# A change to a kernel

A Trainium2 kernel in Tile. Each change is traced through the code before it is run; then its result is given, and at the end why.

## The reference

~~~python
import numpy as np
import jax
import jax.numpy as jnp
def _softmax(x, axis=-1):
    return jax.nn.softmax(x, axis=axis)
def _gelu(x):
    return jax.nn.gelu(x, approximate=True)
def _silu(x):
    return jax.nn.silu(x)
def _sigmoid(x):
    return jax.nn.sigmoid(x)
def _layernorm(x, axis=-1, eps=1e-5):
    m = jnp.mean(x, axis=axis, keepdims=True)
    v = jnp.var(x, axis=axis, keepdims=True)
    return (x - m) / jnp.sqrt(v + eps)
def _scatter_add(tgt, idx, src, axis=0):
    return tgt.at[idx].add(src)
def _segment_sum(src, seg, n):
    return jax.ops.segment_sum(src, seg, n)
kernel_name = 'mk_conv_preact_d1_conv_nchw256_345500'
def setup_inputs(seed: int = 0):
    np.random.seed(seed)
    _w = jnp.asarray
    def _rec_inputs():
        import jax
        import jax.numpy as jnp
        _gk = jax.random.key(seed)
        x = -0.0005153 + 1.001 * jax.random.normal(jax.random.fold_in(_gk, 1), (16, 256, 28, 28), jnp.float32)
        return x
    x = _rec_inputs()
    def _L0_conv_setup():
        import jax, jax.numpy as jnp
        import numpy as np
        EPS = 1e-05
        def amm_conv3x3(x, centroids, w_sub, stride=1):
            B = x.shape[0]
            C, k, s = centroids.shape
            patches = jax.lax.conv_general_dilated_patches(x, (3, 3), (stride, stride), 'SAME')
            Ho, Wo = (patches.shape[2], patches.shape[3])
            p = patches.reshape(B, C, s, Ho * Wo).transpose(0, 3, 1, 2)
            d = jnp.sum(p * p, axis=-1)[..., None] - 2.0 * jnp.einsum('bncs,cks->bnck', p, centroids) + jnp.sum(centroids * centroids, axis=-1)[None, None]
            attn = jax.nn.softmax(-d, axis=-1)
            lut = jnp.einsum('cks,cso->cko', centroids, w_sub)
            out = jnp.einsum('bnck,cko->bno', attn, lut)
            return out.transpose(0, 2, 1).reshape(B, -1, Ho, Wo)
        def bn_inference(x, gamma, beta, mean, var):
            inv = gamma * jax.lax.rsqrt(var + EPS)
            return x * inv[None, :, None, None] + (beta - mean * inv)[None, :, None, None]
        def se_layer(x, w1, b1, w2, b2):
            s = jnp.mean(x, axis=(2, 3))
            s = jax.nn.relu(s @ w1 + b1)
            s = jax.nn.sigmoid(s @ w2 + b2)
            return x * s[:, :, None, None]
        key = jax.random.key(seed)
        ks = jax.random.split(key, 8)
        B, C, H, W = (16, 256, 28, 28)
        k, s, red = (16, 9, 16)
        return {'x': jax.random.normal(ks[0], (B, C, H, W), jnp.float32), 'centroids1': jax.random.normal(ks[1], (C, k, s), jnp.float32), 'wsub1': jax.random.normal(ks[2], (C, s, C), jnp.float32) * 0.05, 'bn1_gamma': jnp.ones((C,), jnp.float32), 'bn1_beta': jnp.zeros((C,), jnp.float32), 'bn1_mean': jax.random.normal(ks[3], (C,), jnp.float32), 'bn1_var': jax.random.uniform(ks[4], (C,), jnp.float32), 'centroids2': jax.random.normal(ks[5], (C, k, s), jnp.float32), 'wsub2': jax.random.normal(ks[6], (C, s, C), jnp.float32) * 0.05, 'bn2_gamma': jnp.ones((C,), jnp.float32), 'bn2_beta': jnp.zeros((C,), jnp.float32), 'bn2_mean': jax.random.normal(jax.random.fold_in(key, 10), (C,), jnp.float32), 'bn2_var': jax.random.uniform(jax.random.fold_in(key, 11), (C,), jnp.float32), 'se_w1': jax.random.normal(ks[7], (C, C // red), jnp.float32) * 0.1, 'se_b1': jnp.zeros((C // red,), jnp.float32), 'se_w2': jax.random.normal(jax.random.fold_in(key, 12), (C // red, C), jnp.float32) * 0.1, 'se_b2': jnp.zeros((C,), jnp.float32)}
    _L0_conv_all = _L0_conv_setup()
    _L0_conv_in = {k: v for k, v in _L0_conv_all.items() if k in ('centroids1', 'wsub1', 'bn1_gamma', 'bn1_beta', 'bn1_mean', 'bn1_var', 'centroids2', 'wsub2', 'bn2_gamma', 'bn2_beta', 'bn2_mean', 'bn2_var', 'se_w1', 'se_b1', 'se_w2', 'se_b2', )}
    del _L0_conv_all
    return {
        "x": x,
        "L0_conv_centroids1": _L0_conv_in["centroids1"],
        "L0_conv_wsub1": _L0_conv_in["wsub1"],
        "L0_conv_bn1_gamma": _L0_conv_in["bn1_gamma"],
        "L0_conv_bn1_beta": _L0_conv_in["bn1_beta"],
        "L0_conv_bn1_mean": _L0_conv_in["bn1_mean"],
        "L0_conv_bn1_var": _L0_conv_in["bn1_var"],
        "L0_conv_centroids2": _L0_conv_in["centroids2"],
        "L0_conv_wsub2": _L0_conv_in["wsub2"],
        "L0_conv_bn2_gamma": _L0_conv_in["bn2_gamma"],
        "L0_conv_bn2_beta": _L0_conv_in["bn2_beta"],
        "L0_conv_bn2_mean": _L0_conv_in["bn2_mean"],
        "L0_conv_bn2_var": _L0_conv_in["bn2_var"],
        "L0_conv_se_w1": _L0_conv_in["se_w1"],
        "L0_conv_se_b1": _L0_conv_in["se_b1"],
        "L0_conv_se_w2": _L0_conv_in["se_w2"],
        "L0_conv_se_b2": _L0_conv_in["se_b2"],
    }
def reference(x, L0_conv_centroids1, L0_conv_wsub1, L0_conv_bn1_gamma, L0_conv_bn1_beta, L0_conv_bn1_mean, L0_conv_bn1_var, L0_conv_centroids2, L0_conv_wsub2, L0_conv_bn2_gamma, L0_conv_bn2_beta, L0_conv_bn2_mean, L0_conv_bn2_var, L0_conv_se_w1, L0_conv_se_b1, L0_conv_se_w2, L0_conv_se_b2):
    import jax
    import jax.numpy as jnp
    def _L0_conv_ref(x, centroids1, wsub1, bn1_gamma, bn1_beta, bn1_mean, bn1_var, centroids2, wsub2, bn2_gamma, bn2_beta, bn2_mean, bn2_var, se_w1, se_b1, se_w2, se_b2):
        import jax, jax.numpy as jnp
        import numpy as np
        EPS = 1e-05
        def amm_conv3x3(x, centroids, w_sub, stride=1):
            B = x.shape[0]
            C, k, s = centroids.shape
            patches = jax.lax.conv_general_dilated_patches(x, (3, 3), (stride, stride), 'SAME')
            Ho, Wo = (patches.shape[2], patches.shape[3])
            p = patches.reshape(B, C, s, Ho * Wo).transpose(0, 3, 1, 2)
            d = jnp.sum(p * p, axis=-1)[..., None] - 2.0 * jnp.einsum('bncs,cks->bnck', p, centroids) + jnp.sum(centroids * centroids, axis=-1)[None, None]
            attn = jax.nn.softmax(-d, axis=-1)
            lut = jnp.einsum('cks,cso->cko', centroids, w_sub)
            out = jnp.einsum('bnck,cko->bno', attn, lut)
            return out.transpose(0, 2, 1).reshape(B, -1, Ho, Wo)
        def bn_inference(x, gamma, beta, mean, var):
            inv = gamma * jax.lax.rsqrt(var + EPS)
            return x * inv[None, :, None, None] + (beta - mean * inv)[None, :, None, None]
        def se_layer(x, w1, b1, w2, b2):
            s = jnp.mean(x, axis=(2, 3))
            s = jax.nn.relu(s @ w1 + b1)
            s = jax.nn.sigmoid(s @ w2 + b2)
            return x * s[:, :, None, None]
        out = amm_conv3x3(x, centroids1, wsub1, stride=1)
        out = jax.nn.relu(bn_inference(out, bn1_gamma, bn1_beta, bn1_mean, bn1_var))
        out = amm_conv3x3(out, centroids2, wsub2, stride=1)
        out = bn_inference(out, bn2_gamma, bn2_beta, bn2_mean, bn2_var)
        out = se_layer(out, se_w1, se_b1, se_w2, se_b2)
        return jax.nn.relu(out + x)
    def _gn(v, G=32, eps=1e-5):
        B_, C_, H_, W_ = v.shape
        g = v.reshape(B_, G, C_ // G, H_, W_)
        m = jnp.mean(g, axis=(2, 3, 4), keepdims=True)
        s = jnp.var(g, axis=(2, 3, 4), keepdims=True)
        return ((g - m) / jnp.sqrt(s + eps)).reshape(v.shape)
    def _ln_c(v, eps=1e-6):
        m = jnp.mean(v, axis=1, keepdims=True)
        s = jnp.var(v, axis=1, keepdims=True)
        return (v - m) / jnp.sqrt(s + eps)
    def _ln_t(v, eps=1e-5):
        m = jnp.mean(v, axis=-1, keepdims=True)
        s = jnp.var(v, axis=-1, keepdims=True)
        return (v - m) / jnp.sqrt(s + eps)
    def _to_tokens(v):
        B_, C_, H_, W_ = v.shape
        return v.reshape(B_, C_, H_ * W_).transpose(0, 2, 1)
    def _from_tokens(t, like):
        B_, C_, H_, W_ = like.shape
        return t.transpose(0, 2, 1).reshape(B_, C_, H_, W_)
    x = x + _L0_conv_ref(_gn(x), L0_conv_centroids1, L0_conv_wsub1, L0_conv_bn1_gamma, L0_conv_bn1_beta, L0_conv_bn1_mean, L0_conv_bn1_var, L0_conv_centroids2, L0_conv_wsub2, L0_conv_bn2_gamma, L0_conv_bn2_beta, L0_conv_bn2_mean, L0_conv_bn2_var, L0_conv_se_w1, L0_conv_se_b1, L0_conv_se_w2, L0_conv_se_b2)
    return x
~~~

## The kernel

This version passes the check below. Lines that stand in the diff are not repeated here, as marked.

~~~python
from contextlib import ExitStack
# ... lines 2 to 105 stand in the diff
        nc.vector.tensor_mul(sc, sc, ga)
# ... lines 107 to 158 stand in the diff
        for k in range(NB):
            for i in range(2):
                nc.vector.bn_stats(st[:, k, i, :], xs[b][:, k, i * (HW // 2) : (i + 1) * (HW // 2)])
            nc.vector.bn_aggr(mv[:, k, :], st[:, k])
# ... lines 163 to 201 stand in the diff
                nc.tensor.matmul(
                    ps[0:RED], lhsT=w1_sb[:, k, :], rhs=ysum[:, k, i : i + 1],
                    start=(n == 0), stop=(n == 2 * NB - 1),
                )
                n += 1
        hid = small.tile([RED, 1], F32, name="se_hid")
        nc.scalar.activation(hid, ps[0:RED], AF.Relu, bias=b1_sb, scale=1.0 / HW)
# ... lines 209 to 219 stand in the diff
            nc.scalar.activation(
                gt[:, k : k + 1], ps[:, k : k + 1], AF.Exp, bias=nb2_sb[:, k : k + 1], scale=-1.0
# ... lines 222 to 403 stand in the diff
~~~

## The check

Each version is built for the chip and then run in the instruction-level simulator with its race detector on. The run must end, and the outputs must be finite and agree with the reference within bounds. A version can fail by a data race, a semaphore race, a deadlock, NaN or inf, wrong values, a read of memory that it has not written, or a refusal by the build. The simulator fills memory that was never written with NaN and refuses most reads of bytes that still belong to an earlier tile. Tile gives a tile its slot at its first write; tiles of one tag take their slots in the order in which the code first writes them, while other ready work may be reordered; a deadlock over slots is found when the kernel is built. The race detector takes semaphore waits and drains, with what follows from them, as order. Queue order serves between TensorE's matmuls and transposes, except in the row-tile case below; on another engine it does not order a compute instruction's write after an earlier compute instruction's read, whatever the distance. It also counts as data races, when nothing orders them, two engines on one PSUM bank and 32-partition quadrant, reads included; two matmuls from different row tiles of one tiling mode into one bank and quadrant; and two Pool instructions in which different Q7 cores both read or both write the same 16 partitions, the cores being counted from each operand's start partition. A wait on an engine's compute instruction covers its earlier compute instructions. Most reads of SBUF or PSUM bytes last written under another tensor's name are refused, padding included.

## Change 1, to the kernel above

~~~diff
--- before.py
+++ after.py
@@ -2,104 +2,129 @@
 import concourse.bass as bass
 import concourse.tile as tile
 from concourse import mybir
-from concourse.masks import make_identity, make_block_diagonal
+from concourse.masks import make_block_diagonal
 from concourse._compat import with_exitstack
 F32 = mybir.dt.float32
 AF = mybir.ActivationFunctionType
 ALU = mybir.AluOpType
 AX = mybir.AxisListType
 PSUM = bass.MemoryType.PSUM
+DRAM = bass.MemoryType.DRAM
 P = 128
 H = W = 28
 HW = H * W
-WP = W + 2
-NPAD = WP * WP + 4
-RUN = H * WP
+NPAD = (H + 2) * W
 K = 16
-S = 9
-J = 8
-KR = 1 + J * S
-ROWS = 4
-PT = ROWS * W
-PP = ROWS * WP
-HALVES = ((0, 4), (4, 3))
-NPB = 4
+NCH = 3
+NRT = 88
+NT = NRT // 4
+NG = NT // 2
+CPAD = NRT * NCH
 GN_EPS = 1e-5
 BN_EPS = 1e-5
+PROW = [(v, 8) for v in range(7)] + [(24, 1), (27, 1)]
+ONE = 30
+MROW = (7, 15, 23)
+NROW = [r for r in range(32) if r % 8 != 7][:27]
+PXT = ((0, 384, 0, 384), (384, 400, 368, 416))
+UNITS = ((0, 2), (2, 2), (4, 2), (6, 2), (8, 2), (10, 1))
+def prow(j, s):
+    base, step = PROW[j * 3 + s % 3]
+    return base + step * (s // 3)
 @with_exitstack
 def kernel_body(
     ctx: ExitStack,
     tc: tile.TileContext,
     x: bass.AP,
-    cent1: bass.AP,
-    wsub1: bass.AP,
-    g1: bass.AP,
-    be1: bass.AP,
-    mu1: bass.AP,
-    va1: bass.AP,
-    cent2: bass.AP,
-    wsub2: bass.AP,
-    g2: bass.AP,
-    be2: bass.AP,
-    mu2: bass.AP,
-    va2: bass.AP,
+    wd1: bass.AP,
+    cw1: bass.AP,
+    ws1: bass.AP,
+    wd2: bass.AP,
+    cw2: bass.AP,
+    ws2: bass.AP,
+    nhalf: bass.AP,
+    mones: bass.AP,
+    vec: bass.AP,
     se_w1: bass.AP,
     se_b1: bass.AP,
     se_w2: bass.AP,
-    se_b2: bass.AP,
     out: bass.AP,
 ):
     nc = tc.nc
     B, C, _ = x.shape
     NB = C // P
-    NQ = C // 32
-    G = 4 * NQ
     RED = se_w1.shape[1]
-    NPAIR = 16
     const = ctx.enter_context(tc.tile_pool(name="const", bufs=1))
+    dram = ctx.enter_context(tc.tile_pool(name="dram", bufs=1, space=DRAM))
+    drot = ctx.enter_context(tc.tile_pool(name="drot", bufs=3, space=DRAM))
     small = ctx.enter_context(tc.tile_pool(name="small", bufs=3))
-    p_lg = ctx.enter_context(tc.tile_pool(name="p_lg", bufs=2, space=PSUM))
-    p_tp = ctx.enter_context(tc.tile_pool(name="p_tp", bufs=2, space=PSUM))
     p_acc = ctx.enter_context(tc.tile_pool(name="p_acc", bufs=1, space=PSUM))
-    def psum_small(n):
-        t = p_tp.tile([P, 512], F32, tag="tp", name="ps")
-        return t[:, :n]
-    ident = const.tile([P, P], F32, name="ident")
-    make_identity(nc, ident)
+    p_ring = ctx.enter_context(tc.tile_pool(name="p_ring", bufs=6, space=PSUM))
     gmat = const.tile([P, P], F32, name="gmat")
     make_block_diagonal(nc, gmat, 8)
+    ctx.enter_context(tc.manual_schedule())
+    def bank(name):
+        return p_ring.tile([P, 512], F32, tag="ps", name=name)
+    def view(t, off, dims):
+        return bass.AP(t.tensor, t.offset + off, [list(d) for d in dims])
+    DX = CPAD * NPAD
+    d_home = [dram.tile([3 * CPAD, NPAD], F32, name=f"home{i}") for i in range(2)]
+    d_pat = [dram.tile([NRT * 32, HW], F32, name=f"pat{i}") for i in range(3)]
+    d_zero = dram.tile([2, NPAD], F32, name="zero")
+    zo = const.tile([2, NPAD], F32, name="zo")
+    nc.vector.memset(zo, 1.0)
+    nc.vector.memset(zo[0:1], 0.0)
+    xpool = ctx.enter_context(tc.tile_pool(name="xpool", bufs=2))
+    def load_x(b):
+        t = xpool.tile([P, NB, HW], F32, tag="xt", name="xt")
+        nc.sync.dma_start(t, x[b].rearrange("(b p) n -> p b n", p=P))
+        xs[b] = t
+    xs = {}
+    load_x(0)
+    nc.sync.dma_start(d_zero, zo)
+    def zeros(dims):
+        return view(d_zero, 0, dims)
+    with nc.allow_non_contiguous_dma(reason="borders, once"):
+        for t in d_home:
+            nc.scalar.dma_start(view(t, 0, [[NPAD, 3 * CPAD], [29 * W, 2], [1, W]]), zeros([[0, 3 * CPAD], [0, 2], [1, W]]))
+            nc.scalar.dma_start(view(t, C * NPAD, [[DX, 3], [NPAD, CPAD - C], [1, NPAD]]), zeros([[0, 3], [0, CPAD - C], [1, NPAD]]))
+            for dx, col in ((0, 0), (2, W - 1)):
+                nc.scalar.dma_start(
+                    view(t, dx * DX + W + col, [[NPAD, CPAD], [W, H], [1, 1]]), zeros([[0, CPAD], [0, H], [1, 1]])
+                )
+    for t in d_pat:
+        nc.scalar.dma_start(view(t, 7 * HW, [[32 * HW, NRT], [8 * HW, 4], [1, HW]]), zeros([[0, NRT], [0, 4], [1, HW]]))
+        nc.scalar.dma_start(view(t, ONE * HW, [[32 * HW, NRT], [1, HW]]), view(d_zero, NPAD, [[0, NRT], [1, HW]]))
     nc.vector.tensor_scalar_mul(gmat, gmat, 1.0 / 8.0)
-    neghalf = const.tile([P, 1], F32, name="neghalf")
-    nc.vector.memset(neghalf, -0.5)
-    xn_bufs = [const.tile([P, NB, NPAD], F32, name=f"xn{i}") for i in range(3)]
-    h_bufs = [const.tile([P, NB, NPAD], F32, name=f"h{i}") for i in range(2)]
-    for t in xn_bufs + h_bufs:
-        nc.gpsimd.memset(t, 0.0)
-    pt_bufs = [const.tile([KR, NB, RUN], F32, name=f"pt{i}") for i in range(NPB)]
-    for t in pt_bufs:
-        nc.vector.memset(t[0:1], 1.0)
-    vecs = const.tile([P, 8, NB], F32, name="vecs")
+    mhalf = const.tile([P, NB], F32, name="mhalf")
+    nc.vector.memset(mhalf, -0.5)
+    def load(ap, name):
+        t = const.tile(list(ap.shape), F32, name=name)
+        nc.sync.dma_start(t, ap)
+        return t
+    vecs = load(vec, "vecs")
+    nhalf_sb = load(nhalf, "nhalf_sb")
+    mones_sb = load(mones, "mones_sb")
+    wd = [load(wd1, "wd0")]
+    cw = [load(cw1, "cw0")]
+    ws = [load(ws1, "ws0")]
+    wd.append(load(wd2, "wd1"))
+    cw.append(load(cw2, "cw1"))
+    ws.append(load(ws2, "ws1"))
     w1_sb = const.tile([P, NB, RED], F32, name="w1_sb")
+    nc.sync.dma_start(w1_sb, se_w1.rearrange("(b p) r -> p b r", p=P))
+    w2_sb = load(se_w2, "w2_sb")
     b1_sb = const.tile([RED, 1], F32, name="b1_sb")
-    w2_sb = const.tile([RED, C], F32, name="w2_sb")
+    nc.sync.dma_start(b1_sb, se_b1.rearrange("(p o) -> p o", o=1))
     nb2_sb = const.tile([P, NB], F32, name="nb2_sb")
-    with nc.allow_non_contiguous_dma(reason="per-channel vectors"):
-        for i, v in enumerate((g1, be1, mu1, va1, g2, be2, mu2, va2)):
-            nc.scalar.dma_start(vecs[:, i, :], v.rearrange("(b p) -> p b", p=P))
-        nc.scalar.dma_start(nb2_sb, se_b2.rearrange("(b p) -> p b", p=P))
-        nc.scalar.dma_start(b1_sb, se_b1.rearrange("(p o) -> p o", o=1))
-    nc.scalar.dma_start(w1_sb, se_w1.rearrange("(b p) r -> p b r", p=P))
-    nc.scalar.dma_start(w2_sb, se_w2)
-    nc.vector.tensor_scalar_mul(nb2_sb, nb2_sb, -1.0)
+    nc.vector.tensor_scalar_mul(nb2_sb, vecs[:, :, 8], -1.0)
     def rsqrt(dst, src, eps, n):
         t = small.tile([P, n], F32, name="rs_t")
         nc.gpsimd.tensor_scalar(t, src, eps, None, op0=ALU.add)
         nc.gpsimd.tensor_tensor(dst, t, mhalf[:, :n], ALU.pow)
-    mhalf = const.tile([P, NB], F32, name="mhalf")
-    nc.vector.memset(mhalf, -0.5)
     bn = []
     for l in range(2):
-        ga, be, mu, va = (vecs[:, 4 * l + i, :] for i in range(4))
+        ga, be, mu, va = (vecs[:, :, 4 * l + i] for i in range(4))
         sc = const.tile([P, NB], F32, name=f"bnsc{l}")
         sh = const.tile([P, NB], F32, name=f"bnsh{l}")
         rsqrt(sc, va, BN_EPS, NB)
@@ -107,52 +132,32 @@
         nc.vector.tensor_mul(sh, mu, sc)
         nc.vector.tensor_sub(sh, be, sh)
         bn.append((sc, sh))
-    wd = [const.tile([KR, G, P], F32, name=f"wd{l}") for l in range(2)]
-    lut = [const.tile([P, G, C], F32, name=f"lut{l}") for l in range(2)]
-    def setup_layer(l, cent, wsub, spool):
-        wdl, lutl = wd[l], lut[l]
-        nc.vector.memset(wdl, 0.0)
-        cv = cent.rearrange("(q j r) s k -> r j s q k", j=J, r=4)
-        wv = wsub.rearrange("(q j r) s o -> r s j q o", j=J, r=4)
-        for j in range(J):
-            for r in range(4):
-                nc.scalar.dma_start(
-                    wdl[1 + j : KR : J, r * NQ : (r + 1) * NQ, j * K : (j + 1) * K],
-                    cv[r, j],
-                )
-        for r in range(4):
-            ws = spool.tile([KR, NQ, C], F32, name="ws")
-            nc.gpsimd.memset(ws[0:1], 0.0)
-            for s in range(S):
-                nc.sync.dma_start(ws[1 + J * s : 1 + J * (s + 1)], wv[r, s])
-            for qi in range(NQ):
-                g = r * NQ + qi
-                ps = psum_small(C)
-                nc.tensor.matmul(ps, lhsT=wdl[:, g, :], rhs=ws[:, qi, :], start=True, stop=True)
-                nc.scalar.copy(lutl[:, g, :], ps)
-        wf = wdl.rearrange("p g m -> p (g m)")
-        for c0 in range(0, G * P, 512):
-            sq = spool.tile([KR, 512], F32, name="sq")
-            nc.vector.tensor_mul(sq, wf[:, c0 : c0 + 512], wf[:, c0 : c0 + 512])
-            ps = psum_small(512)
-            nc.tensor.matmul(ps[0:1], lhsT=neghalf[0:KR], rhs=sq, start=True, stop=True)
-            nc.scalar.copy(wf[0:1, c0 : c0 + 512], ps[0:1])
-    def inner(t, b, r0=0, nr=H):
-        v = t[:, b, 0 : WP * WP].rearrange("p (r w) -> p r w", w=WP)
-        return v[:, 1 + r0 : 1 + r0 + nr, 1 : 1 + W]
-    with tc.tile_pool(name="setup", bufs=2) as spool:
-        setup_layer(0, cent1, wsub1, spool)
-        setup_layer(1, cent2, wsub2, spool)
-    xpool = ctx.enter_context(tc.tile_pool(name="xpool", bufs=3))
-    ypool = ctx.enter_context(tc.tile_pool(name="ypool", bufs=1))
-    zpool = ctx.enter_context(tc.tile_pool(name="zpool", bufs=5))
-    apool = ctx.enter_context(tc.tile_pool(name="apool", bufs=3))
-    xs = {}
-    def load_x(b):
-        t = xpool.tile([P, NB, HW], F32, name="xt")
-        nc.sync.dma_start(t, x[b].rearrange("(b p) n -> p b n", p=P))
-        xs[b] = t
+    spool_cm = tc.tile_pool(name="setup", bufs=2)
+    def setup_codes(l, spool):
+        wf = wd[l].rearrange("p t m -> p (t m)")
+        n = NT * 64
+        for c0 in range(0, n, 512):
+            m = min(512, n - c0)
+            sq = spool.tile([P, 512], F32, name="sq")
+            nc.gpsimd.tensor_tensor(sq[:, :m], wf[:, c0 : c0 + m], wf[:, c0 : c0 + m], ALU.mult)
+            ps = bank("sqp")
+            nc.tensor.matmul(ps[:, :m], lhsT=nhalf_sb, rhs=sq[:, :m], start=True, stop=True)
+            nc.vector.tensor_add(wf[:, c0 : c0 + m], wf[:, c0 : c0 + m], ps[:, :m])
+        nc.vector.tensor_add(wd[l], wd[l], mones_sb.unsqueeze(1).to_broadcast([P, NT, 64]))
+    with spool_cm as spool:
+        setup_codes(0, spool)
+        setup_codes(1, spool)
+    hpool = ctx.enter_context(tc.tile_pool(name="hpool", bufs=1))
+    ppool = ctx.enter_context(tc.tile_pool(name="ppool", bufs=5))
+    tpool = ctx.enter_context(tc.tile_pool(name="tpool", bufs=5))
+    epool = ctx.enter_context(tc.tile_pool(name="epool", bufs=8))
+    npool = ctx.enter_context(tc.tile_pool(name="npool", bufs=4))
+    rpool = ctx.enter_context(tc.tile_pool(name="rpool", bufs=2))
+    mxs = [const.tile([P, 8, 32], F32, name=f"mx{i}") for i in range(2)]
+    for t in mxs:
+        nc.vector.memset(t, 0.0)
     gst = {}
+    nrm = {}
     def gn_stats(b):
         st = small.tile([P, NB, 2, 6], F32, name="gn_st")
         mv = small.tile([P, NB, 2], F32, name="gn_mv")
@@ -163,39 +168,61 @@
         gst[b] = mv
     def gn_mean(b):
         mv = gst[b]
-        ps = psum_small(2 * NB)
+        ps = bank("gnp")[:, : 2 * NB]
         nc.tensor.matmul(ps, lhsT=gmat, rhs=mv.rearrange("p b t -> p (b t)"), start=True, stop=True)
-        gm = small.tile([P, NB, 2], F32, name="gn_gm")
+        gm = small.tile([P, NB, 2], F32, name="gn_gm", bufs=6)
         nc.vector.tensor_copy(gm.rearrange("p b t -> p (b t)"), ps)
         dv = small.tile([P, NB], F32, name="gn_dv")
         nc.vector.tensor_sub(dv, mv[:, :, 0], gm[:, :, 0])
         nc.vector.tensor_mul(dv, dv, dv)
         gst[b] = gm, dv
     def gn_var(b):
-        gm, dv = gst[b]
-        ps = psum_small(NB)
+        gm, dv = gst.pop(b)
+        ps = bank("gnp")[:, :NB]
         nc.tensor.matmul(ps, lhsT=gmat, rhs=dv, start=True, stop=True)
         var = small.tile([P, NB], F32, name="gn_var")
         nc.vector.tensor_add(var, gm[:, :, 1], ps)
-        rstd = small.tile([P, NB], F32, name="gn_rstd")
+        rstd = small.tile([P, NB], F32, name="gn_rstd", bufs=6)
         rsqrt(rstd, var, GN_EPS, NB)
-        gst[b] = gm, rstd
+        nrm[b] = gm, rstd
+    homes = {}
     def gn_apply(b):
-        gm, rstd = gst.pop(b)
+        gm, rstd = nrm[b]
+        t = hpool.tile([P, NB, HW], F32, tag="xn", name="xn")
+        xt = xs.pop(b)
         for k in range(NB):
-            nc.vector.tensor_scalar(
-                inner(xn_bufs[b % 3], k),
-                xs[b][:, k].rearrange("p (r w) -> p r w", w=W),
-                gm[:, k, 0:1],
-                rstd[:, k : k + 1],
-                op0=ALU.subtract,
-                op1=ALU.mult,
-            )
+            nc.gpsimd.tensor_scalar(
+                t[:, k], xt[:, k], gm[:, k, 0:1], rstd[:, k : k + 1], op0=ALU.subtract, op1=ALU.mult
+            )
+        homes[0, b] = t
+    def pat_of(l, b):
+        if l == 0:
+            return d_pat[2 if b == 1 else 0]
+        return d_pat[0 if b == B - 1 else 1]
+    def to_home(l, b, part):
+        src, dst = homes[l, b], d_home[l]
+        if part == 0:
+            nc.sync.dma_start(view(dst, DX + W, [[NPAD, P], [P * NPAD, NB], [1, HW]]), src)
+            return
+        k, dx = (part - 1) // 2, 2 * ((part - 1) % 2)
+        img = src[:, k].rearrange("p (r w) -> p r w", w=W)
+        to = dx * DX + k * P * NPAD + W
+        if dx == 0:
+            nc.sync.dma_start(view(dst, to + 1, [[NPAD, P], [W, H], [1, W - 1]]), img[:, :, 0 : W - 1])
+        else:
+            nc.sync.dma_start(view(dst, to, [[NPAD, P], [W, H], [1, W - 1]]), img[:, :, 1:W])
+    def to_pat(l, b, n):
+        dx, j = n // 3, n % 3
+        base, step = PROW[j * 3 + dx]
+        nc.sync.dma_start(
+            view(pat_of(l, b), base * HW, [[32 * HW, NRT], [step * HW, 3], [1, HW]]),
+            view(d_home[l], dx * DX + j * NPAD, [[3 * NPAD, NRT], [W, 3], [1, HW]]),
+        )
     ys = {}
     se = {}
     def se_hidden(b):
         _, ysum = ys[b]
-        ps = psum_small(1)
+        ps = bank("sep")[:, :1]
         n = 0
         for k in range(NB):
             for i in range(2):
@@ -209,11 +236,10 @@
         se[b] = hid
     def se_gate(b):
         hid = se[b]
-        ps = psum_small(NB)
+        ps = bank("sep")[:, :NB]
         for k in range(NB):
             nc.tensor.matmul(
-                ps[:, k : k + 1], lhsT=w2_sb[:, k * P : (k + 1) * P], rhs=hid,
-                start=True, stop=True,
+                ps[:, k : k + 1], lhsT=w2_sb[:, k * P : (k + 1) * P], rhs=hid, start=True, stop=True
             )
         gt = small.tile([P, NB], F32, name="se_gt")
         for k in range(NB):
@@ -222,182 +248,309 @@
             )
         nc.vector.tensor_scalar_add(gt, gt, 1.0)
         nc.vector.reciprocal(gt, gt)
-        se[b] = gt
-    def finish(b):
-        gt = se.pop(b)
-        y, _ = ys.pop(b)
-        xt = xs.pop(b)
-        for k in range(NB):
-            yk = y[:, k].rearrange("p (r w) -> p r w", w=W)
-            nc.vector.scalar_tensor_tensor(
-                yk, yk, gt[:, k : k + 1], inner(xn_bufs[b % 3], k), op0=ALU.mult, op1=ALU.add
-            )
-        nc.vector.scalar_tensor_tensor(y, y, 0.0, xt, op0=ALU.max, op1=ALU.add)
-        nc.sync.dma_start(out[b].rearrange("(b p) n -> p b n", p=P), y)
-    def im2col(l, b, n):
-        q, r = n % 4, n // 4
-        src = xn_bufs[b % 3] if l == 0 else h_bufs[b % 2]
-        t = pt_bufs[im2col.count % NPB]
-        im2col.count += 1
-        for s in range(S):
-            off = (s // 3) * WP + s % 3
+        gm, rstd = nrm[b]
+        nb = small.tile([P, NB], F32, name="se_nb")
+        nc.vector.tensor_mul(nb, gm[:, :, 0], rstd)
+        nc.vector.tensor_scalar_mul(nb, nb, -1.0)
+        se[b] = gt, nb
+    def finish(b, k):
+        gt, nb = se[b]
+        y, _ = ys[b]
+        _, rstd = nrm[b]
+        xt = xs[b]
+        nc.scalar.activation(y[:, k], y[:, k], AF.Identity, bias=nb[:, k : k + 1], scale=gt[:, k : k + 1])
+        nc.vector.scalar_tensor_tensor(y[:, k], xt[:, k], rstd[:, k : k + 1], y[:, k], op0=ALU.mult, op1=ALU.add)
+        nc.vector.scalar_tensor_tensor(y[:, k], y[:, k], 0.0, xt[:, k], op0=ALU.max, op1=ALU.add)
+    def store(b):
+        nc.sync.dma_start(out[b].rearrange("(b p) n -> p b n", p=P), ys.pop(b)[0])
+        for d in (se, nrm, xs):
+            d.pop(b)
+    def patches(u):
+        g0, ng = u["span"]
+        px, n, wpx, wn = u["px"]
+        pt = ppool.tile([P, 4, 416], F32, tag="pt", name="pt")
+        nc.sync.dma_start(
+            pt[:, : 2 * ng, :wn],
+            view(pat_of(u["l"], u["b"]), 2 * g0 * P * HW + wpx, [[HW, P], [P * HW, 2 * ng], [1, wn]]),
+        )
+        u["pt"] = pt
+        u["mx"] = mxs[u["n"] % 2]
+    def logits(u, gi, first, rows, n):
+        l, g = u["l"], u["span"][0] + gi
+        bs = [bank("lg") for _ in range(4)]
+        for i in range(4):
+            for h in range(2):
+                nc.tensor.matmul(
+                    bs[i][64 * h : 64 * h + 64, :n],
+                    lhsT=wd[l][32 * i : 32 * i + rows, 2 * g + h, :],
+                    rhs=u["pt"][32 * i : 32 * i + rows, 2 * gi + h, first : first + n],
+                    start=True, stop=True,
+                )
+        return bs
+    def a_logits(u, gi):
+        u["lg", gi] = logits(u, gi, 0, 31, u["px"][3])
+    def a_turn(u, gi):
+        n = u["px"][3]
+        zs = []
+        for i in range(4):
+            z = tpool.tile([P, 416], F32, tag="z", name="z")
+            nc.vector.transpose(z[:, :n], u["lg", gi][i][:, :n])
+            zs.append(z)
+        u["z", gi] = zs
+        del u["lg", gi]
+    def a_max(u, gi):
+        n = u["px"][3]
+        for i, z in enumerate(u.pop(("z", gi))):
+            nc.vector.tensor_reduce(
+                u["mx"][:, 4 * gi + i].rearrange("p (c b) -> p b c", c=2)[:, : n // 32],
+                z[:, :n].rearrange("p (b c k) -> p b c k", c=2, k=K),
+                axis=AX.X, op=ALU.max,
+            )
+    def m_turn(u):
+        ng = u["span"][1]
+        mt = small.tile([P, 8, 32], F32, name="mt")
+        nc.vector.transpose(
+            mt[:, : 4 * ng].rearrange("p a b -> p (a b)"), u["mx"][:, : 4 * ng].rearrange("p a b -> p (a b)")
+        )
+        u["mt"] = mt
+    def m_out(u):
+        ng = u["span"][1]
+        d = drot.tile([2 * 8 * 64, 32], F32, tag="dm", name="dm")
+        for h in range(2):
             nc.sync.dma_start(
-                t[1 + J * s : 1 + J * (s + 1)],
-                src[32 * q + r : 32 * q + r + 4 * J - 3 : 4, :, off : off + RUN],
-            )
-        return t
-    im2col.count = 0
-    def logits(u):
-        l, g, pt, k, (t0, nt) = u["l"], u["g"], u["pt"], u["k"], u["half"]
-        lg = p_lg.tile([P, 512], F32, tag="lg", name="lg")
-        for i in range(nt):
-            c0 = (t0 + i) * PP
+                view(d, h * 16384, [[32, 64], [2048, 4 * ng], [1, 32]]), u["mt"][64 * h : 64 * h + 64, : 4 * ng]
+            )
+        u["dm"] = d
+    def m_in(u):
+        px, n, wpx, _ = u["px"]
+        ng = u["span"][1]
+        for h in range(2):
+            nc.sync.dma_start(
+                u["pt"][7::8, h : 2 * ng : 2, px - wpx : px - wpx + n],
+                view(u["dm"], h * 16384 + px - wpx, [[512, 16], [8192, ng], [1, n]]),
+            )
+    def b_logits(u, gi):
+        px, n, wpx, _ = u["px"]
+        u["lg", gi] = logits(u, gi, px - wpx, 31, n)
+    def b_exp(u, gi):
+        n = u["px"][1]
+        es = []
+        for bk in u.pop(("lg", gi)):
+            e = epool.tile([P, 400], F32, tag="e", name="e")
+            nc.scalar.activation(e[:, :n], bk[:, :n], AF.Exp, scale=2.0)
+            es.append(e)
+        u["e", gi] = es
+    def b_num(u, gi):
+        l, g, n = u["l"], u["span"][0] + gi, u["px"][1]
+        bs = [bank("nm") for _ in range(2)]
+        for i, e in enumerate(u.pop(("e", gi))):
+            for h in range(2):
+                nc.tensor.matmul(
+                    bs[h][32 * i : 32 * i + 32, :n],
+                    lhsT=cw[l][64 * h : 64 * h + 64, g, i, :],
+                    rhs=e[64 * h : 64 * h + 64, :n],
+                    start=True, stop=True,
+                )
+        u["nm", gi] = bs
+    def b_keep(u, gi):
+        n, ng = u["px"][1], u["span"][1]
+        if gi == 0:
+            u["q"] = npool.tile([P, 4 * 400], F32, tag="q", name="q")
+        for h, bk in enumerate(u.pop(("nm", gi))):
+            nc.scalar.copy(u["q"][:, (2 * gi + h) * n : (2 * gi + h + 1) * n], bk[:, :n])
+    def s_out(u):
+        m = 2 * u["span"][1] * u["px"][1]
+        u["ds"] = drot.tile([16, 1600], F32, tag="ds", name="ds")
+        nc.sync.dma_start(view(u["ds"], 0, [[m, 16], [1, m]]), u["q"][7::8, :m])
+    def s_in(u):
+        m = 2 * u["span"][1] * u["px"][1] // 8
+        u["sp"] = small.tile([P, 200], F32, name="sp")
+        nc.sync.dma_start(u["sp"][:, :m], view(u["ds"], 0, [[m, P], [1, m]]))
+    def r_make(u):
+        m = 2 * u["span"][1] * u["px"][1] // 8
+        sp = u["sp"][:, :m]
+        nc.scalar.activation(sp, sp, AF.Ln)
+        nc.scalar.activation(sp, sp, AF.Exp, scale=-1.0)
+    def r_out(u):
+        m = 2 * u["span"][1] * u["px"][1] // 8
+        u["dr"] = drot.tile([16, 1600], F32, tag="dr", name="dr")
+        nc.sync.dma_start(view(u["dr"], 0, [[m, P], [1, m]]), u["sp"][:, :m])
+    def r_in(u):
+        m = 2 * u["span"][1] * u["px"][1]
+        u["rt"] = rts[u["n"] % 2]
+        nc.sync.dma_start(u["rt"][7::8, :m], view(u["dr"], 0, [[m, 16], [1, m]]))
+    MASK = [31] * 32
+    for ni, r in enumerate(NROW):
+        MASK[r] = MROW[ni // 9]
+    for r in MROW:
+        MASK[r] = r
+    def c_scale(u, gi):
+        n = u["px"][1]
+        for h in range(2):
+            a = (2 * gi + h) * n
+            rb = rpool.tile([P, 400], F32, tag="rb", name="rb", bufs=3)
+            nc.vector.stream_shuffle(rb[:, :n], u["rt"][:, a : a + n], MASK)
+            nc.gpsimd.tensor_tensor(u["q"][:, a : a + n], u["q"][:, a : a + n], rb[:, :n], ALU.mult)
+    def c_look(u, gi, o):
+        l, g, n = u["l"], u["span"][0] + gi, u["px"][1]
+        key = l, u["b"], u["pi"], o
+        if g == 0:
+            accs[key] = p_acc.tile([P, 512], F32, tag=f"acc{o}", name=f"acc{o}")
+        for h in range(2):
+            a = (2 * gi + h) * n
             nc.tensor.matmul(
-                lg[:PP, i * P : (i + 1) * P], lhsT=pt[:, k, c0 : c0 + PP], rhs=wd[l][:, g, :],
-                start=True, stop=True,
-            )
-        n = nt * J
-        lv = lg[:PP, : nt * P].rearrange("p (n k) -> p n k", k=K)
-        mx = small.tile([PP, n], F32, tag="mx", name="mx")
-        nc.vector.tensor_reduce(mx, lv, axis=AX.X, op=ALU.max)
-        z = zpool.tile([PP, 4 * P], F32, name="z")
-        zv = z[:, : nt * P].rearrange("p (n k) -> p n k", k=K)
-        nc.vector.tensor_tensor(zv, lv, mx.unsqueeze(2).to_broadcast([PP, n, K]), ALU.subtract)
-        nc.scalar.activation(z[:, : nt * P], z[:, : nt * P], AF.Exp, scale=2.0)
-        u["z"], u["zv"], u["n"] = z, zv, n
-    def normalise(u):
-        zv, n = u["zv"], u["n"]
-        sm = small.tile([PP, n], F32, tag="sm", name="sm")
-        nc.vector.tensor_reduce(sm, zv, axis=AX.X, op=ALU.add)
-        nc.vector.reciprocal(sm, sm)
-        nc.gpsimd.tensor_tensor(zv, zv, sm.unsqueeze(2).to_broadcast([PP, n, K]), ALU.mult)
-    def transpose(u):
-        z, nt = u["z"], u["half"][1]
-        tp = p_tp.tile([P, 512], F32, tag="tp", name="tp")
-        for i in range(nt):
-            nc.tensor.transpose(tp[:, i * PP : (i + 1) * PP], z[:, i * P : (i + 1) * P], ident[:PP, :PP])
-        at = apool.tile([P, 4 * PT], F32, name="at")
-        nc.scalar.copy(
-            at[:, : nt * PT].rearrange("p (r w) -> p r w", w=W),
-            tp[:, : nt * PP].rearrange("p (r w) -> p r w", w=WP)[:, :, 0:W],
-        )
-        u["at"] = at
-    def lookup(u):
-        l, g, hi, nt, acc = u["l"], u["g"], u["hi"], u["half"][1], u["acc"]
-        for o in range(NB):
-            if u["first"]:
-                acc[o, hi] = p_acc.tile([P, 512], F32, tag=f"acc{o}{hi}", name=f"acc{o}{hi}")
-            nc.tensor.matmul(
-                acc[o, hi][:, : nt * PT], lhsT=lut[l][:, g, o * P : (o + 1) * P],
-                rhs=u["at"][:, : nt * PT], start=u["first"], stop=u["last"],
-            )
-        if u["last"]:
-            evacuate(u)
-    def evacuate(u):
-        l, b, hi, (t0, nt), acc = u["l"], u["b"], u["hi"], u["half"], u["acc"]
+                accs[key][:, :n], lhsT=ws[l][:, 2 * g + h, o * P : (o + 1) * P], rhs=u["q"][:, a : a + n],
+                start=(g == 0 and h == 0), stop=(g == NG - 1 and h == 1),
+            )
+        if g == NG - 1:
+            evacuate(u, o, accs.pop(key))
+    accs = {}
+    def evacuate(u, o, acc):
+        l, b, pi = u["l"], u["b"], u["pi"]
+        px, n = u["px"][:2]
         sc, sh = bn[l]
-        if l == 1 and b not in ys:
-            y = ypool.tile([P, NB, HW], F32, name="y")
-            ysum = small.tile([P, NB, 2], F32, name="ysum")
-            ys[b] = y, ysum
-        for o in range(NB):
-            a = acc[o, hi][:, : nt * PT]
-            if l == 0:
-                nc.scalar.activation(
-                    inner(h_bufs[b % 2], o, t0 * ROWS, nt * ROWS),
-                    a.rearrange("p (r w) -> p r w", w=W),
-                    AF.Relu, bias=sh[:, o : o + 1], scale=sc[:, o : o + 1],
-                )
-            else:
-                y, ysum = ys[b]
-                nc.scalar.activation(
-                    y[:, o, t0 * PT : (t0 + nt) * PT], a, AF.Identity,
-                    bias=sh[:, o : o + 1], scale=sc[:, o : o + 1],
-                    accum_out=ysum[:, o, hi : hi + 1],
-                )
+        if l == 0:
+            if (1, b) not in homes:
+                homes[1, b] = hpool.tile([P, NB, HW], F32, tag="h", name="h")
+            nc.scalar.activation(
+                homes[1, b][:, o, px : px + n], acc[:, :n], AF.Relu,
+                bias=sh[:, o : o + 1], scale=sc[:, o : o + 1],
+            )
+        else:
+            if b not in ys:
+                y = hpool.tile([P, NB, HW], F32, tag="y", name="y")
+                ysum = small.tile([P, NB, 2], F32, name="ysum")
+                ys[b] = y, ysum
+            y, ysum = ys[b]
+            nc.scalar.activation(
+                y[:, o, px : px + n], acc[:, :n], AF.Identity,
+                bias=sh[:, o : o + 1], scale=sc[:, o : o + 1], accum_out=ysum[:, o, pi : pi + 1],
+            )
+    rts = [const.tile([P, 1600], F32, name=f"rt{i}") for i in range(2)]
+    for t in rts:
+        nc.gpsimd.memset(t, 0.0)
     stages = [(0, 0)]
     for b in range(B):
         if b + 1 < B:
             stages.append((0, b + 1))
         stages.append((1, b))
-    pairs = [(l, b, n) for l, b in stages for n in range(NPAIR)]
-    units = []
-    accs = {}
-    for pi, (l, b, n) in enumerate(pairs):
-        for k in range(NB):
-            for hi, half in enumerate(HALVES):
-                units.append({
-                    "l": l, "b": b, "pi": pi, "k": k, "hi": hi, "half": half,
-                    "g": (n // 4) * NQ + k * 4 + n % 4,
-                    "first": n == 0 and k == 0, "last": n == NPAIR - 1 and k == NB - 1,
-                    "acc": accs.setdefault((l, b), {}),
-                })
-    NU = NPAIR * NB * 2
+    NS = 2 * NG
+    LB, LN, LC = 3, 4, 9
     jobs = {}
+    def at(slot, half, f, *a):
+        jobs.setdefault((slot, half), []).append((f, a))
+    n = nu = 0
     for si, (l, b) in enumerate(stages):
-        if l == 0 and b >= 1 and b + 1 < B:
-            t = si * NU
-            for at, f in ((20, load_x), (30, gn_stats), (36, gn_mean), (40, gn_var), (44, gn_apply)):
-                jobs.setdefault(t + at, []).append((f, b + 1))
+        for pi, px in enumerate(PXT):
+            for g0, ng in UNITS:
+                u = {"l": l, "b": b, "pi": pi, "px": px, "span": (g0, ng), "n": nu}
+                nu += 1
+                for gi in range(ng):
+                    s = n + gi
+                    at(s, 0, a_logits, u, gi)
+                    at(s, 1, a_turn, u, gi)
+                    at(s, 8, a_max, u, gi)
+                    at(s + LB, 5, b_logits, u, gi)
+                    at(s + LB, 6, b_exp, u, gi)
+                    at(s + LN, 3, b_num, u, gi)
+                    at(s + LN, 4, b_keep, u, gi)
+                    at(s + LC - 1, 2, c_scale, u, gi)
+                    at(s + LC, 2, c_look, u, gi, 0)
+                    at(s + LC, 7, c_look, u, gi, 1)
+                at(n - 4, 9, patches, u)
+                e = n + ng - 1
+                at(e, 9, m_turn, u)
+                at(e, 9, m_out, u)
+                at(e + 1, 4, m_in, u)
+                at(e + LN, 7, s_out, u)
+                at(e + LN + 1, 4, s_in, u)
+                at(e + LN + 1, 7, r_make, u)
+                at(e + LN + 1, 9, r_out, u)
+                at(e + LN + 2, 4, r_in, u)
+                n += ng
+    NSLOT = n
+    def prep(l, b, t):
+        for i in range(5):
+            at(t + i // 2, 4, to_home, l, b, i)
+        for i in range(9):
+            at(t + 3 + i, 8, to_pat, l, b, i)
+    for si, (l, b) in enumerate(stages):
+        t = si * NS
+        if l == 0 and b >= 2:
+            t0 = t - NS
+            at(t0, 9, load_x, b)
+            for k, f in enumerate((gn_stats, gn_mean, gn_var, gn_apply)):
+                at(t0 + 2 + k, 9, f, b)
+            prep(0, b, t0 + 6)
         if l == 1:
-            t = (si + 1) * NU
-            for at, f in ((7, se_hidden), (9, se_gate), (12, finish)):
-                jobs.setdefault(t + at, []).append((f, b))
+            prep(1, b, t - NS + (0 if 0 < b < B - 1 else 9))
+            te = t + NS + LC
+            at(te - 1, 9, load_x, b)
+            at(te + 1, 9, se_hidden, b)
+            at(te + 2, 9, se_gate, b)
+            for k in range(NB):
+                at(te + 3 + k, 9, finish, b, k)
+            at(te + 5, 9, store, b)
     for b in range(min(2, B)):
-        load_x(b)
-        gn_stats(b)
-        gn_mean(b)
-        gn_var(b)
-        gn_apply(b)
-    AHEAD = NPB - 1
-    pts = {pi: im2col(*pairs[pi]) for pi in range(min(AHEAD, len(pairs)))}
-    LN, LT, LL = 1, 3, 4
-    for t in range(len(units) + 16):
-        if t < len(units):
-            u = units[t]
-            if u["k"] == 0 and u["hi"] == 0 and u["pi"] + AHEAD < len(pairs):
-                pts[u["pi"] + AHEAD] = im2col(*pairs[u["pi"] + AHEAD])
-            u["pt"] = pts[u["pi"]]
-            logits(u)
-        if 0 <= t - LN < len(units):
-            normalise(units[t - LN])
-        if 0 <= t - LT < len(units):
-            transpose(units[t - LT])
-        if 0 <= t - LL < len(units):
-            lookup(units[t - LL])
-            units[t - LL] = None
-        for f, b in jobs.pop(t, ()):
+        if b:
+            load_x(b)
+        for f in (gn_stats, gn_mean, gn_var, gn_apply):
             f(b)
-    assert not jobs
-_INS = (
-    "x",
-    "L0_conv_centroids1", "L0_conv_wsub1",
-    "L0_conv_bn1_gamma", "L0_conv_bn1_beta", "L0_conv_bn1_mean", "L0_conv_bn1_var",
-    "L0_conv_centroids2", "L0_conv_wsub2",
-    "L0_conv_bn2_gamma", "L0_conv_bn2_beta", "L0_conv_bn2_mean", "L0_conv_bn2_var",
-    "L0_conv_se_w1", "L0_conv_se_b1", "L0_conv_se_w2", "L0_conv_se_b2",
-)
+        for i in range(5):
+            to_home(0, b, i)
+        for i in range(9):
+            to_pat(0, b, i)
+    for key in sorted(jobs):
+        for f, a in jobs[key]:
+            f(*a)
+_NAMES = ("L0_conv_centroids", "L0_conv_wsub")
+def _lay_out(inputs):
+    import numpy as np
+    f = lambda n: np.asarray(inputs[n], dtype=np.float32)
+    x = f("x")
+    bsz, ch = x.shape[:2]
+    arrays = {"in_x": x.reshape(bsz, ch, -1)}
+    for l in ("1", "2"):
+        cent, wsub = f(_NAMES[0] + l), f(_NAMES[1] + l)
+        wd = np.zeros((P, NT, 64), np.float32)
+        cw = np.zeros((P, NG, 4, 32), np.float32)
+        ws = np.zeros((P, NT, ch), np.float32)
+        for c in range(ch):
+            rt, j = divmod(c, NCH)
+            t, i = divmod(rt, 4)
+            g, h = divmod(t, 2)
+            for s in range(9):
+                r = NROW[9 * j + s]
+                wd[32 * i + prow(j, s), t, K * j : K * j + K] = cent[c, :, s]
+                cw[64 * h + K * j : 64 * h + K * j + K, g, i, r] = cent[c, :, s]
+                ws[32 * i + r, t] = wsub[c, s]
+        for h in range(2):
+            for j in range(4):
+                cw[64 * h + K * j : 64 * h + K * j + K, :, :, 8 * j + 7] = 1.0
+        arrays["in_wd" + l], arrays["in_cw" + l], arrays["in_ws" + l] = wd, cw, ws
+    nhalf = np.zeros((P, P), np.float32)
+    mones = np.zeros((P, 64), np.float32)
+    for i in range(4):
+        nhalf[32 * i : 32 * i + 32, 32 * i + ONE] = -0.5
+        for j in range(NCH):
+            mones[32 * i + MROW[j], K * j : K * j + K] = -1.0
+    arrays["in_nhalf"], arrays["in_mones"] = nhalf, mones
+    names = [f"L0_conv_bn{l}_{v}" for l in "12" for v in ("gamma", "beta", "mean", "var")] + ["L0_conv_se_b2"]
+    arrays["in_vec"] = np.stack([f(n).reshape(-1, P).T for n in names], axis=2)
+    for n in ("se_w1", "se_b1", "se_w2"):
+        arrays["in_" + n] = f("L0_conv_" + n)
+    return {n: np.ascontiguousarray(a) for n, a in arrays.items()}, x.shape
 def kernel(**inputs):
-    import numpy as _np
     import concourse.bacc as _bacc
     import concourse.tile as _tile
     from concourse import mybir as _mybir
     from concourse.bass_utils import run_bass_kernel_spmd as _run
     nc = _bacc.Bacc("TRN2", target_bir_lowering=False, num_devices=1)
-    arrays, args = {}, []
-    for name in _INS:
-        a = _np.asarray(inputs[name])
-        if name == "x":
-            shape = a.shape
-            a = a.reshape(shape[0], shape[1], -1)
-        elif "centroids" in name:
-            a = a.transpose(0, 2, 1)
-        a = _np.ascontiguousarray(a)
-        arrays[f"in_{name}_dram"] = a
-        args.append(nc.dram_tensor(f"in_{name}_dram", a.shape, _mybir.dt.from_np(a.dtype), kind="ExternalInput").ap())
-    flat = arrays["in_x_dram"].shape
+    arrays, shape = _lay_out(inputs)
+    args = [nc.dram_tensor(n, a.shape, _mybir.dt.from_np(a.dtype), kind="ExternalInput").ap() for n, a in arrays.items()]
+    flat = arrays["in_x"].shape
     args.append(nc.dram_tensor("out_0_dram", flat, _mybir.dt.float32, kind="ExternalOutput").ap())
-    with _tile.TileContext(nc, schedule_with_timeline_sim=True) as tc:
+    with _tile.TileContext(nc) as tc:
         kernel_body(tc, *args)
     r = _run(nc, [arrays], core_ids=[0])
     return r.results[0]["out_0_dram"].reshape(shape)
~~~

### Trace

1. Diff inventory.
   - Constants and arguments: host-packed weights, `PROW`, `MROW`, `NROW`, `PXT`, `UNITS`.
   - Pools: DRAM `d_home[2]`, `d_pat[3]`, `d_zero` and `drot`. PSUM `p_ring` has 6 banks and `p_acc` has two tags.
   - Setup: border zeros, `setup_codes`.
   - GroupNorm: output to `xn`; then `to_home`, `to_pat`.
   - SE and `finish`: per block, with `x` loaded again.
   - Units: `patches`, logits twice, maximum through `dm`, exponentials, numerators, reciprocals through `ds`/`dr`, lookup.
   - Scheduling: `jobs` keyed by (slot, half) under `manual_schedule`. `_lay_out` on the host.

2. PSUM. Ring 6 plus `acc0`, `acc1` is 8 banks. In `logits`, row tile i writes only `bs[i]`, with h choosing columns 0 or 64. In `b_num`, row half h writes only `bs[h]`. The Trainium skill's PSUM page says two TensorE writes from different row tiles of one tiling mode into one bank and quadrant collide; here each row tile has its own bank. In one slot the order is four banks (0), read (1), two banks (3), read (4), four banks (5), read (6), so every releaser precedes the next demand. This closes.

3. SBUF bytes per partition.
   - `const`: 512 + 3360 + 32 + 96 + 512 + 256 + 11264 + 11264 + 45056 + 128 + 1024 + 64 + 128 + 2048 + 12800 = 88544.
   - `xpool` 12544, `hpool` 18816, `ppool` 33280, `tpool` 8320, `epool` 12800, `npool` 25600, `rpool` 4800.
   - `small` about 6912.
   - The sum is 211616, against about 208 KiB. It fits by about 1,200. `setup` closes before `hpool` opens.

4. Does the maximum return to the right place? After two transposes, `mt` has partition 64h + 16j + b, and DRAM holds h·16384 + (4gi+i)·2048 + 512j + pixel. `m_in` reads step 512 over 16 partitions `7::8` and step 8192 over gi. For the second range, px - wpx = 16 and 16 + 400 = 416. `mones` subtracts it through rows 7, 15, 23. The addresses agree.

5. Do denominators and lookup agree? Columns 8j+7 of `cw` sum 16 exponentials. Padded channels give exp(0), sum 16, so Ln is finite. `ds` is 16·m values read as 128·(m/8): m = 1536, 1600, 768, 800 all divide by 8. `NROW` is 27 rows, and `MASK` sends each to 7, 15 or 23. The algebra closes.

6. Can rotating buffers be demanded before their last user is emitted? `q` is allocated at s0+4 half 4 and last read at s0+10 half 7; users starting at s0-6, -4, -2 and 0 make 4, and `npool` has 4. `pt` is allocated at s0-4 half 9 and last read at s0+4 half 5; with the one-group unit at most 5 are live, and `ppool` has 5. `rt`: unit n+2 arrives at s0+11, after `c_scale` of unit n at s0+9. `xt`: normalisation holds it in even stages, slots 0 to 5, and `finish` in odd stages from slot 8. No cycle appears.

7. Does the single `h` buffer hold long enough? Stage (0,0) has t=0; its last `c_look` with o=1 is at 21+9 = 30 half 7. `prep(1,0,...)` begins at 44-22+9 = 31, after that. `to_home` is at slots 31 to 33 half 4. The next `h` is first written at 22+19 = 41. This closes.

8. Is the patch matrix complete before `patches` reads it? The patch jobs are `at(t + 3 + i, 8, to_pat, l, b, i)`, with t=31 for l=1, b=0. They fall at slots 34, 35, ..., 40 (i=6), 41 (i=7), 42 (i=8), half 8. Stage (1,0) has si=2 and n=44. Its first unit uses `at(n - 4, 9, patches, u)`, which is slot 40 half 9. Keys run in `sorted(jobs)` order, so this load is traced after i=6 but before i=7 and i=8. Dependency tracking can order a read only after writes already traced; the two later copies become writes after a read.

9. Which bytes does that load touch? `pat_of(1,0)` is `d_pat[1]`. Unit 0 has span (0,2), so it reads four blocks of 128 rows, all 32 rows per row tile. i=7 is dx=2, j=1, `PROW[5]` = (5,8): rows 5, 13, 21. i=8 is dx=2, j=2, `PROW[8]` = (27,1): rows 27, 28, 29. Setup fills only rows 7, 15, 23, 31 and 30.

10. Could `d_pat[1]` have had an earlier user? Image 0 of layer 0 uses `d_pat[0]`, image 1 uses `d_pat[2]`, and the pre-loop only calls `to_pat(0, b, i)` for b=0 and 1. `prep(0, 2, ...)` also writes `d_pat[0]`. Nothing has written those six rows of `d_pat[1]`, so the DMA takes never-written DRAM into `pt`, and rows 0 to 30 all enter the logits.

11. Do the other stages share this? `prep(0, b, t0+6)` ends its copies at t0+17 half 8, before slot 18 half 9. Middle images of layer 1 start at 0 and end at slot 11. The last image also starts at 9, so its unit 0 would read stale rows of `d_pat[0]`, later than the failure at image 0. For unit 1 of stage (1,0), `patches` is at 46-4 = 42 half 9, after i=8 at 42 half 8, so the miss is confined to unit 0.

12. Weighing. Space, banks, layouts and rotations hold on the printed lines. The certain fault is the load at slot 40 half 9, ahead of the copies at 41 and 42: first a read of never-written DRAM rows. NaN would follow if that read is let through, and for the last image stale values. The forecast is the unwritten read.

Verdict before the run: it reads memory that it has not written, or goes out of bounds (chance of passing: 4 in 100).

### Result

The version produced NaN or inf.

~~~text
NonfiniteError: pat1_82 has 36864 nan elements, 18.75%
~~~

## Trying a fix

Steps 8 to 10 found this. `pat1_82` is `d_pat[1]`; the load covers 4 · 128 · 384 = 196608 elements, and six unwritten rows in 32 are 18.75%, or 36864. All nine `to_pat` copies must precede slot 40 half 9; `prep` also serves step 11's last image.

~~~diff
--- before.py
+++ after.py
@@ -474,5 +474,5 @@
             at(t + i // 2, 4, to_home, l, b, i)
         for i in range(9):
-            at(t + 3 + i, 8, to_pat, l, b, i)
+            at(t + 3 + i // 2, 8, to_pat, l, b, i)
     for si, (l, b) in enumerate(stages):
         t = si * NS
~~~

With t=31 the copies fall at slots 34 to 38, after `to_home` ends at 33 half 4 and before `patches` at 40 half 9. The last image gains the same margin. Earlier copies could overwrite a matrix still wanted, but in each stage the buffer's previous reader has traced its loads before the stage starts. No tile or bank is added. A fault in later stages or at the tail, never yet reached, is the remaining risk. Chance of passing: 83 in 100.

The patched version passed the check.

The run confirms that unit 0's load was too early; the patched version was not run on a chip. The patch cures the fault and keeps the lead of `patches`. It gives up the spread of one copy per slot, also for layer 0 and the middle images, which had room. A later slot in `at(n - 4, 9, patches, u)` is another place, which no run tried, so "must precede slot 40 half 9" holds only while that line stands.

## Why change 1 failed

The deciding rule comes from the code: `for key in sorted(jobs)` fixes the emission order, and a read emitted before its writer cannot wait for it. Before the change, `im2col` filled its tile straight from `xn_bufs` or `h_bufs`, with no DRAM matrix assembled slot by slot in between. A chip would be harmed too, since the load would take whatever DRAM held into the logits.

The trace in hindsight. The cause was forecast rightly, but the run reports it as NaN, where step 12 says "The forecast is the unwritten read". That outcome is a miss; the step did add that NaN would follow if the read were let through. Steps 8 to 10 decided it, and the message's share of missing elements confirms their six rows. The patched version settles the doubts over banks for the simulator only. The second fault of step 11, the last image, was never run alone; in the patched version its copies end six slots before its stage, ahead of the load four slots before it.

To carry over. When staged copies into a scratch buffer are placed by slot number, compare the slot and half of the last copy with those of the earliest prefetch, separately for every stage whose copies start at a different offset, because a read emitted first takes the rows as they are.
